# A change to a kernel

A Trainium2 kernel in raw Bass. Each change is traced through the code before it is run; then its result is given, and at the end why.

## The inputs

From the reference program:

~~~python
kernel_name = 'mk_gnn_preln_d4_gnn_r32_09e8a2'
~~~

The reference program's inputs, by name, type and shape:

~~~text
x: float32 [50000, 64]
src: int32 [50000]
dst: int32 [50000]
edge_attr_4: float32 [50000, 4]
edge_attr_5: float32 [50000, 5]
edge_weight: float32 [50000]
L0_gnn_W_lin: float32 [64, 128]
L0_gnn_b_lin: float32 [128]
L0_gnn_W_edge: float32 [5, 128]
L0_gnn_b_edge: float32 [128]
L0_gnn_att: float32 [1, 2, 128]
L0_gnn_bias: float32 [64]
L1_gnn_WM: float32 [4, 128, 64]
L1_gnn_bM: float32 [4, 64]
L1_gnn_WU: float32 [4, 1216, 64]
L1_gnn_bU: float32 [4, 64]
L1_gnn_gamma_t: float32 [4, 64]
L1_gnn_beta_t: float32 [4, 64]
L1_gnn_Wmix: float32 [4, 64, 64]
L1_gnn_bmix: float32 [4, 64]
L1_gnn_gamma_o: float32 [4, 64]
L1_gnn_beta_o: float32 [4, 64]
L2_gnn_W1: float32 [64, 64]
L2_gnn_W2: float32 [64, 64]
L3_gnn_weight: float32 [64, 64]
L3_gnn_bias: float32 [64]
~~~

## The kernel

This version passes the check below. Parts that the changes do not touch are left out, as marked.

~~~python
import numpy as np
import concourse.bass as bass
import concourse.mybir as mybir
from concourse.alu_op_type import AluOpType as ALU
from contextlib import ExitStack
F32 = mybir.dt.float32
BF16 = mybir.dt.bfloat16
I32 = mybir.dt.int32
ACT = mybir.ActivationFunctionType
AX = mybir.AxisListType
P = 128
N = 50000
E = 50000
D = 64
LAYERS = 4
TILES = 392
ROWS = TILES * P
HALF = TILES // 2
COLS = HALF * P
TB = 4
STEPS = TILES // TB
EB = TB * P
PAIRS = TB // 2
# ... lines 24 to 30 left out
NSCALE = 1.0 / float(np.sqrt(N))
S0W = 130
PAYW = 8
# ... lines 34 to 39 left out
class Link:
    def __init__(self, eng, sem, base=0, per=None):
        self.eng, self.sem, self.base, self.per, self.n = eng, sem, base, per, 0
    def __call__(self, ins):
        self.n += 1
        ins.then_inc(self.sem, 1)
        self.eng.wait_ge(self.sem, self.base + self.n)
    def end(self):
        assert self.per is None or self.n == self.per, (self.n, self.per)
# ... lines 49 to 55 left out
    def pair(self, name):
        return [self(name + "_0"), self(name + "_1")]
# ... lines 58 to 92 left out
def passed(eng, sems):
    eng.sem_inc(sems("passed"), 1)
def node_rows(table, g, q, n=PAIRS):
    return table.rearrange("(g q p) d -> g p q d", g=2, p=P)[g][:, bass.ds(q, n), :]
def program(nc, io, out):
    with ExitStack() as ctx:
        sems = Sems(nc)
        ctx.enter_context(sems.ctx)
        def dram(name, shape, dt=F32):
            return nc.dram_tensor(name, shape, dt, kind="Internal").ap()
        def sb(name, shape, dt=F32):
            return ctx.enter_context(nc.sbuf_tensor(name, shape, dt))
        K = {}
# ... lines 106 to 109 left out
        K["mask_src"] = dram("mask_src", [STEPS, 2 * EB], BF16)
        K["edge_of"] = dram("edge_of", [P, TILES], I32)
        K["pay_rows"] = dram("pay_rows", [ROWS, PAYW])
# ... lines 113 to 129 stand in the diff
        K["src_src"] = sb("src_src", [P, TILES], I32)
        K["end_dst"] = sb("end_dst", [P, HALF, 2], I32)
        K["end_src"] = sb("end_src", [P, HALF, 2], I32)
# ... lines 133 to 136 left out
        with PhaseSems(nc, "sort_", sems) as own:
            sort_edges(nc, K, own)
        with PhaseSems(nc, "mask_", sems) as own:
            masks(nc, K, own)
        with PhaseSems(nc, "deg_", sems) as own:
            degrees(nc, K, own)
        with PhaseSems(nc, "pay_", sems) as own:
# ... lines 144 to 157 left out
        with PhaseSems(nc, "end_", sems) as own:
            pna_end(nc, K, own)
        sum_edges(nc, K, sems, 0, K["table1"], "dst")
        with PhaseSems(nc, "hid_", sems) as own:
            conv_hidden(nc, K, own)
        sum_edges(nc, K, sems, 1, K["table2"], "dst")
        with PhaseSems(nc, "cou_", sems) as own:
            conv_out(nc, K, own)
        sum_edges(nc, K, sems, 2, K["table3"], "src")
# ... lines 167 to 176 stand in the diff
def start(nc, K, sems):
    io = K["io"]
    with nc.Block() as block:
        @block.sync
        def _(sp):
# ... lines 182 to 188 stand in the diff
        self.s = i * 2 + at
    def n(self, k=1):
        return self.rep * (self.steps * k) + self.i * (2 * k) + (self.at + 1) * k
    def slot(self, k=16):
        return self.rep * (self.steps // 2 * k) + self.i * k + (self.at // 2 + 1) * k
def pipeline(eng, sem, parts, rep=0, steps=STEPS):
    total = steps * sum(k for _, _, k in parts)
    lag = max(l for l, _, _ in parts)
    turns = (steps - lag) // 2
    per_turn = 2 * sum(k for _, _, k in parts)
    link = Link(eng, sem, rep * total)
    def time(t, i=0, inside=False):
        for l, part, k in parts:
            if inside or 0 <= t - l < steps:
                before = link.n
                part(Turn(rep, i, t - l, steps), link)
                assert link.n == before + k, (part, link.n - before, k)
    for t in range(lag):
        time(t)
    done = link.n
    with eng.Fori(0, turns) as i:
        link.base, link.n = rep * total + done + i * per_turn, 0
        time(lag, i, True)
        time(lag + 1, i, True)
    link.base, link.n = rep * total, done + turns * per_turn
    for t in range(lag + 2 * turns, steps + lag):
        time(t)
def sort_edges(nc, K, sems):
    io = K["io"]
    nblk = SORTF // P
    with ExitStack() as ctx:
        sb = lambda n, s, dt=F32: ctx.enter_context(nc.sbuf_tensor("sort_" + n, s, dt))
# ... lines 221 to 227 left out
        index = sb("index", [P, SORTF])
# ... lines 229 to 232 left out
        loaded, turned, to_turn = sems("sort_in"), sems("sort_turned"), sems("sort_to_turn")
# ... lines 234 to 332 left out
    io = K["io"]
    r = ROWS // EB
    with ExitStack() as ctx:
        sb = lambda n, s, dt=F32: ctx.enter_context(nc.sbuf_tensor("mask_" + n, s, dt))
# ... lines 337 to 340 left out
        loaded, ready, stored = sems("mask_in"), sems("mask_ready"), sems("mask_stored")
# ... lines 342 to 366 left out
def degrees(nc, K, sems):
    io = K["io"]
    with ExitStack() as ctx:
        sb = lambda n, s, dt=F32: ctx.enter_context(nc.sbuf_tensor("deg_" + n, s, dt))
        pb = lambda n: ctx.enter_context(nc.psum_tensor("deg_" + n, [P, 512], F32))
# ... lines 372 to 380 left out
        before, total = pb("before"), pb("total")
        deg = [sb("d0", [P, TILES]), sb("d1", [P, TILES])]
        degm, tmp, cum = sb("degm", [P, TILES]), sb("tmp", [P, TILES]), sb("cum", [P, TILES])
        tot = sb("tot", [P, TILES])
        loaded, hot, used, counted = sems("deg_in"), sems("deg_hot"), sems("deg_hot_free"), sems("deg_counted")
        ready, summed = sems("deg_ready"), sems("deg_summed")
        asked, rooted = sems("deg_asked"), sems("deg_rooted")
        by_pair = lambda t: t.rearrange("p (g q) -> p q g", g=2)
        with nc.Block() as block:
# ... lines 390 to 396 left out
            def _(dve):
# ... lines 398 to 409 left out
                with dve.Fori(0, TILES) as i:
                    for n in range(2):
                        dve.wait_ge(used, i * 2 + (n + 1))
# ... lines 413 to 419 left out
                for n, end in enumerate((K["end_dst"], K["end_src"])):
                    dve.wait_ge(summed, n + 1)
                    link(V.tensor_copy(tot[:], total[:, 0:TILES]))
# ... lines 423 to 429 stand in the diff
                link(V.tensor_scalar(K["has"][:], K["deg"][:], 1.0, None, ALU.min))
                link(V.tensor_copy(K["has_s"][:], by_pair(deg[1][:])))
# ... lines 432 to 438 left out
                link(V.tensor_scalar(degm[:], flat(K["deg"]), 1.0, None, ALU.max))
                link(V.tensor_scalar(tot[:], flat(K["deg"]), 1.0, None, ALU.add))
# ... lines 441 to 476 left out
    io = K["io"]
    with ExitStack() as ctx:
        sb = lambda n, s, dt=F32: ctx.enter_context(nc.sbuf_tensor("pay_" + n, s, dt))
        rows = sb("natural", [P, TILES, PAYW])
        dst = sb("dst", [P, TILES], I32)
        index = sb("index", [P, 2, TB], I32)
        got = sb("got", [P, 2, TB, PAYW])
        loaded, packed, put = sems("pay_in"), sems("pay_packed"), sems("pay_put")
        index_in, index_free = sems.pair("pay_index_in"), sems("pay_index_free")
        got_in, stored = sems.pair("pay_got"), sems.pair("pay_stored")
# ... lines 487 to 536 left out
        V = nc.vector
# ... lines 538 to 551 left out
def per_feature(v, n=TB):
    return v.unsqueeze(1).broadcast_to([P, n, v.shape[1]])
def attention_tables(nc, K, sems):
    io = K["io"]
    with ExitStack() as ctx:
        sb = lambda n, s, dt=F32: ctx.enter_context(nc.sbuf_tensor("att_" + n, s, dt))
        pb = lambda n, s: ctx.enter_context(nc.psum_tensor("att_" + n, s, F32))
        x, h_ = sb("x", [P, 2, PAIRS, 2, D]), sb("h", [P, 2, PAIRS, 2 * D])
        hT = sb("hT", [P, 2, PAIRS * P])
        w = sb("w", [P, 4 * D])
        bias, att = sb("bias", [P, 2 * D]), sb("att", [P, 2 * D])
        rows, prod = sb("rows", [P, 2, TB, 2 * D]), sb("prod", [P, TB, 2 * D])
        srow = sb("srow", [P, 2, TB, 2])
        psT, psR = pb("psT", [P, 2, 512]), pb("psR", [P, 2, TB * 2 * D])
        norm = Norm(sb, sems, "att_norm")
        loaded, x_in, x_used = sems("att_in"), sems.pair("att_x_in"), sems("att_x_used")
# ... lines 568 to 641 left out
def attention_edges(nc, K, sems):
    io = K["io"]
    with ExitStack() as ctx:
        sb = lambda n, s, dt=F32: ctx.enter_context(nc.sbuf_tensor("ate_" + n, s, dt))
        pb = lambda n, s: ctx.enter_context(nc.psum_tensor("ate_" + n, s, F32))
        w_edge, att, sel = sb("w_edge", [6, 2 * D]), sb("att", [P, 2]), sb("sel", [2, P])
        index = sb("index", [P, 2, TB], I32)
        pay = sb("pay", [P, 2, TB, PAYW])
        mask = sb("mask", [2, 2, 2, EB], BF16)
        got, gots = sb("got", [P, 2, TB, 2 * D]), sb("gots", [P, 2, TB, 2])
# ... lines 652 to 663 left out
        loaded = sems("ate_in")
        n_ = lambda name: sems("ate_" + name)
        index_in, pay_in, mask_in, got_in, stored = (sems.pair("ate_" + n) for n in
                                                     ("index_in", "pay_in", "mask_in", "got", "stored"))
        LINKS = 2 * 9
        with nc.Block() as block:
# ... lines 670 to 732 left out
            def _(act):
                S = nc.scalar
                S.preload_act_table(ACT.Exp)
                with act.Fori(0, STEPS // 2) as i:
                    for h in range(2):
# ... lines 738 to 748 left out
                        act.wait_ge(n_("back"), t.n())
                        act.wait_ge(stored[h], t.slot())
# ... lines 751 to 757 stand in the diff
            @block.vector
            def _(dve):
                V = nc.vector
                first = Link(dve, sems("ate_first"))
# ... lines 762 to 764 left out
                passed(dve, sems)
                with dve.Fori(0, STEPS // 2) as i:
                    link = Link(dve, sems("ate_link"), i * LINKS, LINKS)
# ... lines 768 to 789 left out
class Turned:
    def __init__(self, nc, sb, pb, sems, name, width=D):
        self.nc, self.width = nc, width
        self.hT = sb(name + "_hT", [P, 2, PAIRS * P])
        self.psT = pb(name + "_psT", [P, 2, 512])
        self.psR = pb(name + "_psR", [P, 2, max(512, TB * width)])
        self.ready, self.turned, self.copied, self.multiplied = (
            sems(name + "_" + n) for n in ("ready", "turned", "copied", "multiplied"))
    def product(self, h):
        return self.psR[:, h, 0:TB * self.width].rearrange("p (n c) -> p n c", n=TB)
    def tensor(self, pe, t, h_, ident, w):
# ... lines 801 to 804 left out
        last.then_inc(self.turned, 1)
        if w is not None:
            pe.wait_ge(self.copied, t.n())
            for k in range(PAIRS):
                last = nc.tensor.matmul(self.psR[:, h, k * 2 * self.width:(k + 1) * 2 * self.width],
                                        self.hT[:, h, k * P:(k + 1) * P], w[:], start=True, stop=True)
            last.then_inc(self.multiplied, 1)
    def scalar(self, act, t):
# ... lines 813 to 822 stand in the diff
def store_rows(act, table, rows, q, sem):
    for g in range(2):
        act.dma_start(node_rows(table, g, q), rows.rearrange("p (k g) c -> p k g c", g=2)[:, :, g, :]).then_inc(sem, 16)
def attention_nodes(nc, K, sems):
    io = K["io"]
    with ExitStack() as ctx:
        sb = lambda n, s, dt=F32: ctx.enter_context(nc.sbuf_tensor("atn_" + n, s, dt))
        pb = lambda n, s: ctx.enter_context(nc.psum_tensor("atn_" + n, s, F32))
        index, got = sb("index", [P, 2, TB], I32), sb("got", [P, 2, TB, S0W])
# ... lines 832 to 834 left out
        w, bias = sb("w", [P, 2 * D]), sb("bias", [P, D])
        rows = sb("msg_rows", [P, 2, TB, D])
        norm = Norm(sb, sems, "atn_norm")
        turn = Turned(nc, sb, pb, sems, "atn")
        loaded, x_in, got_in = sems("atn_in"), sems.pair("atn_x_in"), sems.pair("atn_got")
        stored, rows_ready, used = sems.pair("atn_stored"), sems("atn_rows_ready"), sems("atn_got_used")
        LINKS = 2 * (Norm.LINKS + 8)
        with nc.Block() as block:
            @block.sync
            def _(sp):
                sp.dma_start(w[:], io["w_top"][0]).then_inc(loaded, 16)
                sp.dma_start(bias[:], io["att_bias"]).then_inc(loaded, 16)
                with sp.Fori(0, STEPS // 2) as i:
                    for h in range(2):
                        t = Turn(0, i, h)
                        s = i * 2 + h
                        index_loads(nc, sp, K, sems, "atn", t, index[:].rearrange("p h (k g) -> p h k g", g=2), "end_src", s)
                        for g in range(2):
                            sp.dma_start(x[:, h, :, g, :], node_rows(io["x"], g, s * PAIRS)).then_inc(x_in[h], 16)
            @block.gpsimd
            def _(pool):
                with pool.Fori(0, STEPS // 2) as i:
                    for h in range(2):
                        gathers(nc, pool, sems, "atn", Turn(0, i, h), got, K["att_scan"],
                                index[:, h].rearrange("p (n o) -> p n o", o=1))
            @block.vector
            def _(dve):
                V = nc.vector
                dve.wait_ge(loaded, 32)
                first = Link(dve, sems("atn_first"))
                first(V.memset(norm.eps[:], EPS))
                first(V.tensor_scalar(half_has[:], K["has_s"][:], 0.5, None, ALU.mult))
                passed(dve, sems)
                with dve.Fori(0, STEPS // 2) as i:
                    link = Link(dve, sems("atn_link"), i * LINKS, LINKS)
# ... lines 870 to 911 left out
def pna_edges(nc, K, sems, rep):
    with ExitStack() as ctx:
        sb = lambda n, s, dt=F32: ctx.enter_context(nc.sbuf_tensor("pne_" + n, s, dt))
        pb = lambda n, s: ctx.enter_context(nc.psum_tensor("pne_" + n, s, F32))
        index, mask = sb("index", [P, 2, TB], I32), sb("mask", [P, 2, 2, EB], BF16)
# ... lines 917 to 921 left out
        n_ = lambda name: sems("pne_" + name)
        index_in, mask_in, got_in, stored = (sems.pair("pne_" + n) for n in ("index_in", "mask_in", "got", "stored"))
        ident = K["ident"]
        with nc.Block() as block:
# ... lines 926 to 932 stand in the diff
                                 K["mask_dst"][bass.ds(t.s, 1), :].broadcast_to([P, 2 * EB])).then_inc(mask_in[t.h], 16)
                pipeline(sp, None, [(0, loads, 0)], rep)
            @block.gpsimd
# ... lines 936 to 941 stand in the diff
                pipeline(pool, None, [(0, gathers_a, 0)], rep)
            @block.tensor
            def _(pe):
                def turn(t, link):
# ... lines 946 to 951 left out
                    last.then_inc(n_("turned"), 1)
# ... lines 953 to 961 left out
            def _(act):
                S = nc.scalar
                S.preload_act_table(ACT.Square)
                def square(t, link):
                    act.wait_ge(got_in[t.h], t.slot(16 * TB))
                    S.activation(z[:, t.h, :, 0:D], z[:, t.h, :, D:2 * D], ACT.Square).then_inc(n_("squared"), 1)
                def store(t, link):
                    act.wait_ge(stored[t.h], t.slot())
                    for b in range(2):
# ... lines 971 to 977 stand in the diff
            def _(dve):
                V = nc.vector
                first = Link(dve, sems("pne_first"), rep * 2)
                first(V.memset(sums[:], 0.0))
                first(V.memset(tops[:], 0.0))
                passed(dve, sems)
                def negate(t, link):
                    dve.wait_ge(got_in[t.h], t.slot(16 * TB))
                    V.tensor_scalar(z[:, t.h, :, 2 * D:3 * D], z[:, t.h, :, D:2 * D], -1.0, None, ALU.mult).then_inc(n_("negated"), 1)
                def scan(t, link):
                    dve.wait_ge(n_("turned"), t.n() + 2)
# ... lines 989 to 996 left out
def stores_done(nc, sems, which, rep):
    with nc.Block() as block:
        @block.sync
        def _(sp):
# ... lines 1001 to 1003 left out
            passed(sp, sems)
def pna_nodes(nc, K, sems, rep):
    io = K["io"]
    W = 3 * D
    with ExitStack() as ctx:
# ... lines 1009 to 1026 stand in the diff
            @block.sync
            def _(sp):
                lay = lambda a: a[bass.ds(rep, 1)].rearrange("o p c -> p (o c)")
                sp.dma_start(w_bot[:], lay(io["w_bot"])).then_inc(loaded, 16)
                sp.dma_start(w_own[:], lay(io["w_own"])).then_inc(loaded, 16)
                sp.dma_start(w_agg[:].rearrange("p c w -> p (c w)"), lay(io["w_agg"])).then_inc(loaded, 16)
                sp.dma_start(bM[:], lay(io["bM"])).then_inc(loaded, 16)
# ... lines 1034 to 1042 stand in the diff
                    gathers(nc, pool, sems, "pnn", t, got, K["pna_scan"], index[:, t.h].rearrange("p (n o) -> p n o", o=1))
                pipeline(pool, None, [(0, gather_scans, 0)], rep)
            @block.vector
# ... lines 1046 to 1053 stand in the diff
                def aggregate(t, link):
                    dve.wait_ge(got_in[t.h], t.slot(16 * TB))
                    dve.wait_ge(n_("agg_turned"), t.n(3))
                    link(V.tensor_tensor(mq[:], got[:, t.h, :, 0:2 * D], own(t, "inv", 2 * D), ALU.mult))
# ... lines 1058 to 1087 stand in the diff
                def copy_agg(t, link):
                    act.wait_ge(n_("multiplied"), t.n())
                    for c in range(3):
                        act.wait_ge(n_("agg_turned"), t.n(3) + (c + 4))
                        nc.scalar.copy(aggT[:, t.h, c, :], psT[:, c, :]).then_inc(n_("aggT"), 1)
                def keep_u(t, link):
# ... lines 1094 to 1112 stand in the diff
                        pe.wait_ge(n_("aggT"), t.n(3) + (c - 2))
                        for n in range(TB):
                            last = nc.tensor.transpose(psT[:, c, n * P:(n + 1) * P], agg[:, t.h, n, c * P:(c + 1) * P], ident[:])
# ... lines 1116 to 1121 stand in the diff
                        for c in range(3):
# ... lines 1123 to 1129 stand in the diff
                    pe.wait_ge(n_("u"), t.n())
                    pe.wait_ge(n_("u_kept"), t.n())
# ... lines 1132 to 1138 stand in the diff
    mv, mvr = sb("mv", [P, 2]), sb("mvr", [P, 2])
    raw, rawr = sb("raw", [P, 2]), sb("rawr", [P, 2])
# ... lines 1141 to 1143 left out
    loaded, summed, folded, asked, rooted = (sems(name + "_" + n) for n in ("in", "summed", "folded", "asked", "rooted"))
    with nc.Block() as block:
        @block.vector
        def _(dve):
            V = nc.vector
            dve.wait_ge(loaded, rep * 32 + 32)
            passed(dve, sems)
# ... lines 1151 to 1197 left out
def pna_mix(nc, K, sems, rep):
    io, U = K["io"], K["U"]
    C = PAIRS * P
    with ExitStack() as ctx:
        sb = lambda n, s, dt=F32: ctx.enter_context(nc.sbuf_tensor("mix_" + n, s, dt))
        pb = lambda n, s: ctx.enter_context(nc.psum_tensor("mix_" + n, s, F32))
        gamma, beta = sb("gamma", [P, 1]), sb("beta", [P, 1])
        scale, shift = feature_stats(nc, K, sems, rep, "mix", sb, pb, gamma, beta)
        w, ws, bias, moved = sb("w", [P, 2 * D]), sb("ws", [P, 2 * D]), sb("bias", [P, 1]), sb("moved", [P, 1])
        hT, y, z = sb("hT", [P, 2, C]), sb("y", [P, 2, C]), sb("z", [P, 2, C])
        psM, psB = pb("psM", [P, 2, 512]), pb("psB", [P, 512])
        n_ = lambda name: sems("mix_" + name)
        loaded, hT_in = n_("w_in"), sems.pair("mix_hT_in")
# ... lines 1211 to 1253 left out
                V.sem_inc(n_("scaled"), 1)
# ... lines 1255 to 1265 left out
def pna_out(nc, K, sems, rep):
    io, U = K["io"], K["U"]
    C = PAIRS * P
    with ExitStack() as ctx:
        sb = lambda n, s, dt=F32: ctx.enter_context(nc.sbuf_tensor("pno_" + n, s, dt))
        pb = lambda n, s: ctx.enter_context(nc.psum_tensor("pno_" + n, s, F32))
# ... lines 1272 to 1274 left out
        hT, y, hn = sb("hT", [P, 2, C]), sb("y", [P, 2, C]), sb("hn", [P, 2, C])
        rows = sb("msg_rows", [P, 2, TB, D])
        psR = pb("psR", [P, 2, 512])
        n_ = lambda name: sems("pno_" + name)
        loaded, hT_in, stored = n_("w_in"), sems.pair("pno_hT_in"), sems.pair("pno_stored")
# ... lines 1280 to 1328 left out
def pna_end(nc, K, sems):
    C = PAIRS * P
    with ExitStack() as ctx:
        sb = lambda n, s, dt=F32: ctx.enter_context(nc.sbuf_tensor("end_" + n, s, dt))
        pb = lambda n, s: ctx.enter_context(nc.psum_tensor("end_" + n, s, F32))
        hT, x1, x2 = sb("hT", [P, 2, C]), sb("x1", [P, 2, PAIRS, 2, D]), sb("x2", [P, 2, TB, D])
        hn, rows = sb("hn", [P, TB, D]), sb("rows", [P, 2, TB, D])
        psT = pb("psT", [P, 2, 512])
        norm = Norm(sb, sems, "end_norm")
        n_ = lambda name: sems("end_" + name)
        x_in, stored = sems.pair("end_x_in"), sems.pair("end_stored")
# ... lines 1340 to 1375 left out
                        V.sem_inc(n_("summed"), 1)
# ... lines 1377 to 1393 left out
def sum_edges(nc, K, sems, rep, table, order):
    by_src = order == "src"
    with ExitStack() as ctx:
        sb = lambda n, s, dt=F32: ctx.enter_context(nc.sbuf_tensor("sum%d_" % rep + n, s, dt))
# ... lines 1398 to 1407 left out
        with nc.Block() as block:
# ... lines 1409 to 1452 left out
            def _(dve):
# ... lines 1454 to 1457 left out
                with dve.Fori(0, STEPS // 2) as i:
                    link = Link(dve, link_sem, links_before + i * links, links)
                    for h in range(2):
# ... lines 1461 to 1465 left out
                        dve.wait_ge(n_("turned"), t.n() + 2)
# ... lines 1467 to 1471 left out
            def _(act):
                nc.scalar.preload_act_table(ACT.Square)
                with act.Fori(0, STEPS // 2) as i:
                    for h in range(2):
                        t = Turn(rep, i, h)
                        act.wait_ge(n_("back"), t.n())
# ... lines 1478 to 1484 stand in the diff
    io = K["io"]
    with ExitStack() as ctx:
        sb = lambda n, s, dt=F32: ctx.enter_context(nc.sbuf_tensor("hid_" + n, s, dt))
        pb = lambda n, s: ctx.enter_context(nc.psum_tensor("hid_" + n, s, F32))
        index, got = sb("index", [P, 2, TB], I32), sb("got", [P, 2, TB, D])
# ... lines 1490 to 1492 left out
        turn = Turned(nc, sb, pb, sems, "hid")
        n_ = lambda name: sems("hid_" + name)
        got_in, stored, loaded = sems.pair("hid_got"), sems.pair("hid_stored"), n_("in")
        LINKS = 2 * 2
        with nc.Block() as block:
            @block.sync
            def _(sp):
                sp.dma_start(w[:], io["w1"]).then_inc(loaded, 16)
                with sp.Fori(0, STEPS // 2) as i:
                    for h in range(2):
                        t = Turn(0, i, h)
                        index_loads(nc, sp, K, sems, "hid", t, index[:].rearrange("p h (k g) -> p h k g", g=2), "end_dst", i * 2 + h)
            @block.gpsimd
            def _(pool):
                with pool.Fori(0, STEPS // 2) as i:
                    for h in range(2):
                        gathers(nc, pool, sems, "hid", Turn(0, i, h), got, K["sum_scan"],
# ... lines 1510 to 1547 left out
def conv_out(nc, K, sems):
    io = K["io"]
    with ExitStack() as ctx:
# ... lines 1551 to 1558 left out
        turn = Turned(nc, sb, pb, sems, "cou")
# ... lines 1560 to 1562 left out
        got_in, stored, loaded, x_in = sems.pair("cou_got"), sems.pair("cou_stored"), n_("in"), sems.pair("cou_x_in")
        LINKS = 2 * (Norm.LINKS + 3)
        with nc.Block() as block:
            @block.sync
            def _(sp):
                sp.dma_start(w[:], io["w2"]).then_inc(loaded, 16)
                sp.dma_start(w3[:], io["w3"]).then_inc(loaded, 16)
                with sp.Fori(0, STEPS // 2) as i:
                    for h in range(2):
                        t = Turn(0, i, h)
                        index_loads(nc, sp, K, sems, "cou", t, index[:].rearrange("p h (k g) -> p h k g", g=2), "end_dst", i * 2 + h)
                        sp.wait_ge(n_("summed"), t.n())
                        for g in range(2):
                            sp.dma_start(x2[:, h, :, g, :], node_rows(K["x2"], g, (i * 2 + h) * PAIRS)).then_inc(x_in[h], 16)
            @block.gpsimd
            def _(pool):
                with pool.Fori(0, STEPS // 2) as i:
                    for h in range(2):
                        gathers(nc, pool, sems, "cou", Turn(0, i, h), got, K["sum_scan"],
# ... lines 1582 to 1639 left out
def last_nodes(nc, K, sems):
    io = K["io"]
    with ExitStack() as ctx:
        sb = lambda n, s, dt=F32: ctx.enter_context(nc.sbuf_tensor("fin_" + n, s, dt))
        index, got = sb("index", [P, 2, TB], I32), sb("got", [P, 2, TB, D])
        bias, x3, y = sb("bias", [P, D]), sb("x3", [P, 2, PAIRS, 2, D]), sb("y", [P, 2, TB, D])
        n_ = lambda name: sems("fin_" + name)
        got_in, stored, loaded, x_in = sems.pair("fin_got"), sems.pair("fin_stored"), n_("in"), sems.pair("fin_x_in")
        LINKS = 2 * 3
        with nc.Block() as block:
            @block.sync
            def _(sp):
                sp.dma_start(bias[:], io["last_bias"]).then_inc(loaded, 16)
                with sp.Fori(0, STEPS // 2) as i:
                    for h in range(2):
                        t = Turn(0, i, h)
                        index_loads(nc, sp, K, sems, "fin", t, index[:].rearrange("p h (k g) -> p h k g", g=2), "end_src", i * 2 + h)
                        for g in range(2):
                            sp.dma_start(x3[:, h, :, g, :], node_rows(K["x3"], g, (i * 2 + h) * PAIRS)).then_inc(x_in[h], 16)
            @block.gpsimd
            def _(pool):
                with pool.Fori(0, STEPS // 2) as i:
                    for h in range(2):
                        gathers(nc, pool, sems, "fin", Turn(0, i, h), got, K["sum_scan"],
                                index[:, h].rearrange("p (n o) -> p n o", o=1))
            @block.vector
            def _(dve):
                V = nc.vector
                dve.wait_ge(loaded, 16)
                with dve.Fori(0, STEPS // 2) as i:
                    link = Link(dve, n_("link"), i * LINKS, LINKS)
                    for h in range(2):
                        t = Turn(0, i, h)
                        dve.wait_ge(got_in[h], t.slot(16 * TB))
                        dve.wait_ge(x_in[h], t.slot(32))
# ... lines 1675 to 1693 left out
def layout(inputs):
# ... lines 1695 to 1702 left out
    a["src_sort"] = np.concatenate([g["src"], np.full(pad, PAD_KEY, np.int32),
                                    np.full(P * SORTF - ROWS, 57000, np.int32)]).reshape(P, SORTF)
    i = np.arange(P * SORTF).reshape(P, SORTF)
    a["sort_index"] = i.astype(np.float32)
# ... lines 1707 to 1712 stand in the diff
    tri = np.triu(np.ones((P, P), np.float32))
    sel = np.zeros((P, P), np.float32)
    sel[0, 0:D] = 1.0
    sel[1, D:] = 1.0
    zeros = lambda n: np.zeros((pad, n), np.float32)
# ... lines 1718 to 1729 left out
    wide = lambda v: np.ascontiguousarray(np.broadcast_to(v[:, None, :], (LAYERS, P, D)))
    twice = lambda v: np.ascontiguousarray(np.concatenate([v, v], 1)[:, :, None])
    top = both_halves(g["L1_gnn_WM"][:, :D])
    a["w_top"] = np.concatenate([top, top[:1]])
    a["w_bot"] = both_halves(g["L1_gnn_WM"][:, D:])
# ... lines 1735 to 1741 stand in the diff
        a[name] = twice(g["L1_gnn_" + name])
    a["w1"], a["w2"] = both_halves(g["L2_gnn_W1"]), both_halves(g["L2_gnn_W2"])
# ... lines 1744 to 1756 left out
~~~

## The check

Each version is built for the chip and then run in the instruction-level simulator with its race detector on. The run must end, and the outputs must be finite and agree with the reference within bounds. A version can fail by a data race, a semaphore race, a deadlock, NaN or inf, wrong values, a read of memory that it has not written, or a refusal by the build. The simulator fills memory that was never written with NaN and refuses most reads of bytes that still belong to an earlier tile. The race detector takes semaphore waits and drains, with what follows from them, as order. Queue order serves between TensorE's matmuls and transposes, except in the row-tile case below; on another engine it does not order a compute instruction's write after an earlier compute instruction's read, whatever the distance. It also counts as data races, when nothing orders them, two engines on one PSUM bank and 32-partition quadrant, reads included; two matmuls from different row tiles of one tiling mode into one bank and quadrant; and two Pool instructions in which different Q7 cores both read or both write the same 16 partitions, the cores being counted from each operand's start partition. A wait on an engine's compute instruction covers its earlier compute instructions. Most reads of SBUF or PSUM bytes last written under another tensor's name are refused, padding included.

## Change 1, to the kernel above

~~~diff
--- before.py
+++ after.py
@@ -113,17 +113,17 @@
         K["pay_sorted"] = dram("pay_sorted", [P, TILES * PAYW])
         K["att_table"] = dram("att_table", [ROWS, 2 * D])
         K["att_src"] = dram("att_src", [ROWS, 2])
-        K["att_scan"] = dram("att_scan", [ROWS, S0W])
+        K["att_scan"] = dram("att_scan", [ROWS + 1, S0W])
         K["x1"] = dram("x1", [ROWS, D])
         K["x2"] = dram("x2", [ROWS, D])
         K["x3"] = dram("x3", [ROWS, D])
         K["hT"] = dram("hT", [P, COLS])
         K["msg_table"] = dram("msg_table", [ROWS, D])
-        K["pna_scan"] = dram("pna_scan", [ROWS, 4 * D])
+        K["pna_scan"] = dram("pna_scan", [ROWS + 1, 4 * D])
         K["table1"] = dram("table1", [ROWS, D])
         K["table2"] = dram("table2", [ROWS, D])
         K["table3"] = dram("table3", [ROWS, D])
-        K["sum_scan"] = dram("sum_scan", [ROWS, D])
+        K["sum_scan"] = dram("sum_scan", [ROWS + 1, D])
         K["ident"] = sb("ident", [P, P])
         K["fold"] = sb("fold", [P, P])
         K["dst_src"] = sb("dst_src", [P, TILES], I32)
@@ -167,10 +167,10 @@
         with PhaseSems(nc, "fin_", sems) as own:
             last_nodes(nc, K, own)
 FREE_TWO = ("pay_index_free", "att_x_used", "att_h_turned", "ate_scored", "ate_scan_done", "atn_got_used",
-            "pne_turned", "pne_scanned", "pne_copied", "pnn_got_used", "pnn_multiplied", "mix_mixed", "mix_biased",
+            "pne_turned", "pne_scanned", "pne_copied", "pnn_got_used", "pnn_multiplied", "pnn_own", "mix_mixed", "mix_biased",
             "pno_made", "pno_rows", "end_summed", "sum_turned", "sum_scanned", "sum_copied", "hid_got_used",
             "cou_got_used", "cou_summed", "fin_got_used")
-FREE_ONE = {"pnn_own_used": 1, "pnn_product_used": 1, "pnn_u_kept": 1, "pnn_aggT": 3, "pnn_agg_turned": 6, "pnn_u_turned": 2}
+FREE_ONE = {"pnn_own_used": 2, "pnn_product_used": 1, "pnn_u_kept": 1, "pnn_aggT": 3, "pnn_agg_turned": 6, "pnn_u_turned": 2}
 FREE_DMA = {"pay_stored": 16, "att_stored": 64, "ate_stored": 16, "atn_stored": 80, "pne_stored": 16,
             "pno_stored": 48, "end_stored": 64, "sum_stored": 16, "hid_stored": 32, "cou_stored": 64,
             "fin_stored": 32}
@@ -182,7 +182,10 @@
             sp.dma_start(K["ident"][:], io["consts"][:, 0:P]).then_inc(sems("const_in"), 16)
             sp.dma_start(K["fold"][:], io["consts"][:, P:2 * P]).then_inc(sems("const_in"), 16)
             sp.dma_start(K["dst_src"][:], io["src_cols"]).then_inc(sems("const_in"), 16)
-            sp.wait_ge(sems("const_in"), 48)
+            for name in ("att_scan", "pna_scan", "sum_scan"):
+                table = K[name][ROWS:ROWS + 1, :]
+                sp.dma_start(table, io["zeros"][:, 0:table.shape[1]]).then_inc(sems("const_in"), 16)
+            sp.wait_ge(sems("const_in"), 96)
 class Turn:
     def __init__(self, rep, i, at, steps=STEPS):
         self.rep, self.i, self.at, self.steps, self.h = rep, i, at, steps, at % 2
@@ -423,7 +426,9 @@
                     link(V.tensor_tensor_scan(cum[:], ones[:], tot[:], 0.0, ALU.mult, ALU.add))
                     link(V.tensor_tensor(cum[:], cum[:], tot[:], ALU.subtract))
                     link(V.tensor_tensor(cum[:], cum[:], before[:, 0:TILES], ALU.add))
-                    link(V.tensor_scalar(cum[:], cum[:], -1.0, 0.0, ALU.add, ALU.max))
+                    link(V.tensor_scalar(tot[:], deg[n][:], 1.0, None, ALU.min))
+                    link(V.scalar_tensor_tensor(cum[:], cum[:], -1.0 - ROWS, tot[:], ALU.add, ALU.mult))
+                    link(V.tensor_scalar(cum[:], cum[:], float(ROWS), None, ALU.add))
                     link(V.tensor_copy(end[:], by_pair(cum[:])))
                     V.sem_inc(ready, 1)
                 link(V.tensor_copy(K["deg"][:], by_pair(deg[0][:])))
@@ -751,7 +756,7 @@
                         S.copy(out[:, h, :, 0:2 * D], psN[:]).then_inc(n_("out"), 1)
                         S.copy(out[:, h, :, 2 * D:S0W], psD[:, :, 0:2]).then_inc(n_("out"), 1)
                         act.wait_ge(n_("out"), t.n(2))
-                        act.dma_start(K["att_scan"].rearrange("(t p) c -> p t c", p=P)[:, bass.ds((i * 2 + h) * TB, TB), :],
+                        act.dma_start(K["att_scan"][0:ROWS, :].rearrange("(t p) c -> p t c", p=P)[:, bass.ds((i * 2 + h) * TB, TB), :],
                                       out[:, h]).then_inc(stored[h], 16)
                 for h in range(2):
                     act.wait_ge(stored[h], 16 + 16 * (STEPS // 2))
@@ -813,10 +818,11 @@
         act.wait_ge(self.turned, t.n())
         self.nc.scalar.copy(self.hT[:, t.h], self.psT[:, t.h, 0:PAIRS * P]).then_inc(self.copied, 1)
 def index_loads(nc, sp, K, sems, name, t, index, ends, s):
-    sp.wait_ge(sems(name + "_got_used"), t.n())
+    sp.wait_ge(sems.pair(name + "_got")[t.h], t.slot(16 * TB) - 16 * TB)
     sp.dma_start(index[:, t.h], K[ends][:, bass.ds(s * PAIRS, PAIRS), :]).then_inc(sems.pair(name + "_index_in")[t.h], 16)
 def gathers(nc, pool, sems, name, t, got, table, index):
     pool.wait_ge(sems.pair(name + "_index_in")[t.h], t.slot())
+    pool.wait_ge(sems(name + "_got_used"), t.n())
     passed(pool, sems)
     for n in range(TB):
         gather(pool, got[:, t.h, n, :], table, index[:, n]).then_inc(sems.pair(name + "_got")[t.h], 16)
@@ -926,7 +932,7 @@
             @block.sync
             def _(sp):
                 def loads(t, link):
-                    sp.wait_ge(n_("turned"), t.n())
+                    sp.wait_ge(got_in[t.h], t.slot(16 * TB) - 16 * TB)
                     sp.dma_start(index[:, t.h, :], K["dst_src"][:, bass.ds(t.s * TB, TB)]).then_inc(index_in[t.h], 16)
                     sp.wait_ge(n_("scanned"), t.n())
                     sp.dma_start(mask[:, t.h].rearrange("p a f -> p (a f)"),
@@ -936,6 +942,7 @@
             def _(pool):
                 def gathers_a(t, link):
                     pool.wait_ge(index_in[t.h], t.slot())
+                    pool.wait_ge(n_("turned"), t.n())
                     passed(pool, sems)
                     for j in range(TB):
                         gather(pool, z[:, t.h, j, D:2 * D], K["msg_table"], index[:, t.h, j:j + 1]).then_inc(got_in[t.h], 16)
@@ -971,7 +978,7 @@
                         act.wait_ge(n_("back"), t.n(2) + (b - 1))
                         S.copy(out[:, t.h, :, b * 2 * D:(b + 1) * 2 * D], psB[:, b]).then_inc(n_("copied"), 1)
                     act.wait_ge(n_("copied"), t.n(2) + 2)
-                    act.dma_start(K["pna_scan"].rearrange("(t p) c -> p t c", p=P)[:, bass.ds(t.s * TB, TB), :],
+                    act.dma_start(K["pna_scan"][0:ROWS, :].rearrange("(t p) c -> p t c", p=P)[:, bass.ds(t.s * TB, TB), :],
                                   out[:, t.h]).then_inc(stored[t.h], 16)
                 pipeline(act, None, [(0, square, 0), (1, store, 0)], rep)
             @block.vector
@@ -1009,18 +1016,18 @@
         sb = lambda n, s, dt=F32: ctx.enter_context(nc.sbuf_tensor("pnn_" + n, s, dt))
         pb = lambda n, s: ctx.enter_context(nc.psum_tensor("pnn_" + n, s, F32))
         index, got = sb("index", [P, 2, TB], I32), sb("got", [P, 2, TB, 4 * D])
-        hT = sb("hT", [P, 2, PAIRS * P])
+        hT, hT2 = sb("hT", [P, 2, PAIRS * P]), sb("hT2", [P, 2, PAIRS * P])
         w_bot, w_own, w_agg = sb("w_bot", [P, 2 * D]), sb("w_own", [P, 2 * D]), sb("w_agg", [P, 3, W])
-        bM, bU, tiny = sb("bM", [P, D]), sb("bU", [P, D]), sb("tiny", [P, 1])
-        mq, mm, m2 = sb("mq", [P, TB, 2 * D]), sb("mm", [P, TB, 2 * D]), sb("m2", [P, TB, D])
+        bM, bU, tiny = sb("bM", [P, D]), sb("bU", [P, 1]), sb("tiny", [P, 1])
+        mq, m2 = sb("mq", [P, TB, 2 * D]), sb("m2", [P, TB, D])
         base = sb("base", [P, TB, D])
         agg = sb("agg", [P, 2, TB, 6 * D])
         aggT = sb("aggT", [P, 2, 3, TB * P])
         u0, u1, u2 = sb("u0", [P, TB, D]), sb("u1", [P, TB, D]), sb("u2", [P, 2, PAIRS, 2 * D])
-        psO, psT = pb("psO", [P, 512]), pb("psT", [P, 3, 512])
+        psO, psT = pb("psO", [P, 2, 512]), pb("psT", [P, 3, 512])
         psH, psU = pb("psH", [P, TB, 256]), pb("psU", [P, 512])
         n_ = lambda name: sems("pnn_" + name)
-        loaded, got_in, hT_in = n_("in"), sems.pair("pnn_got"), sems.pair("pnn_hT_in")
+        loaded, got_in, hT_in, hT2_in = n_("in"), sems.pair("pnn_got"), sems.pair("pnn_hT_in"), sems.pair("pnn_hT2_in")
         ident, U = K["ident"], K["U"]
         agg_of = lambda t, a: agg[:, t.h, :, a * D:(a + 1) * D]
         with nc.Block() as block:
@@ -1034,9 +1041,12 @@
                 sp.dma_start(bU[:], lay(io["bU"])).then_inc(loaded, 16)
                 def loads(t, link):
                     index_loads(nc, sp, K, sems, "pnn", t, index[:].rearrange("p h (k g) -> p h k g", g=2), "end_dst", t.s)
+                    sp.wait_ge(n_("own"), t.n())
+                    sp.dma_start(hT[:, t.h], K["hT"][:, bass.ds(t.s * (PAIRS * P), PAIRS * P)]).then_inc(hT_in[t.h], 16)
+                def load_again(t, link):
                     sp.wait_ge(n_("multiplied"), t.n())
-                    sp.dma_start(hT[:, t.h], K["hT"][:, bass.ds(t.s * (PAIRS * P), PAIRS * P)]).then_inc(hT_in[t.h], 16)
-                pipeline(sp, None, [(0, loads, 0)], rep)
+                    sp.dma_start(hT2[:, t.h], K["hT"][:, bass.ds(t.s * (PAIRS * P), PAIRS * P)]).then_inc(hT2_in[t.h], 16)
+                pipeline(sp, None, [(0, loads, 0), (2, load_again, 0)], rep)
             @block.gpsimd
             def _(pool):
                 def gather_scans(t, link):
@@ -1046,8 +1056,10 @@
             def _(dve):
                 V = nc.vector
                 dve.wait_ge(loaded, rep * 80 + 80)
-                first = Link(dve, n_("first"), rep)
+                first = Link(dve, n_("first"), rep * 2)
                 first(V.memset(tiny[:], 1e-30))
+                first(V.tensor_scalar(bU[:], bU[:], NSCALE, None, ALU.mult))
+                V.sem_inc(n_("scaled"), 1)
                 passed(dve, sems)
                 def own(t, name, w=D):
                     return K[name][:, bass.ds(t.s * PAIRS, PAIRS), :].rearrange("p k g -> p (k g)").unsqueeze(2).broadcast_to([P, TB, w])
@@ -1058,30 +1070,31 @@
                     link(V.tensor_tensor(m2[:], mq[:, :, D:2 * D], mq[:, :, D:2 * D], ALU.mult))
                     link(V.tensor_tensor(m2[:], mq[:, :, 0:D], m2[:], ALU.subtract))
                     V.tensor_scalar(agg_of(t, 4), m2[:], 0.0, None, ALU.max).then_inc(n_("var"), 1)
-                    dve.wait_ge(n_("own"), t.n())
-                    link(V.tensor_tensor(base[:], psO[:, 0:TB * D].rearrange("p (n d) -> p n d", d=D), per_feature(bM[:]), ALU.add))
+                    dve.wait_ge(n_("own"), t.n() + 2)
+                    link(V.tensor_tensor(base[:], psO[:, t.h, 0:TB * D].rearrange("p (n d) -> p n d", d=D), per_feature(bM[:]), ALU.add))
                     V.sem_inc(n_("own_used"), 1)
-                    V.tensor_tensor(mm[:], got[:, t.h, :, 2 * D:4 * D], own(t, "has", 2 * D), ALU.mult).then_inc(n_("got_used"), 1)
                     link(V.tensor_tensor(base[:], base[:], own(t, "has"), ALU.mult))
                     link(V.tensor_tensor(agg_of(t, 0), mq[:, :, D:2 * D], base[:], ALU.add))
-                    V.tensor_tensor(agg_of(t, 1), mm[:, :, 0:D], base[:], ALU.add)
-                    V.tensor_tensor(agg_of(t, 2), base[:], mm[:, :, D:2 * D], ALU.subtract)
+                    V.tensor_tensor(agg_of(t, 1), got[:, t.h, :, 2 * D:3 * D], base[:], ALU.add)
+                    V.tensor_tensor(agg_of(t, 2), base[:], got[:, t.h, :, 3 * D:4 * D], ALU.subtract)
                     link(V.tensor_tensor(agg_of(t, 5), agg_of(t, 0), own(t, "deg"), ALU.mult))
                     V.sem_inc(n_("agg"), 1)
+                    V.sem_inc(n_("got_used"), 1)
                 def combine(t, link):
                     dve.wait_ge(n_("multiplied"), t.n() + 2)
                     dve.wait_ge(n_("u_turned"), t.n())
-                    V.tensor_tensor(u0[:], psH[:, :, 0:D], per_feature(bU[:]), ALU.add)
                     link(V.tensor_tensor(u1[:], psH[:, :, D:2 * D], own(t, "amp"), ALU.mult))
-                    link(V.scalar_tensor_tensor(u0[:], u0[:], NSCALE, u1[:], ALU.mult, ALU.add))
+                    link(V.scalar_tensor_tensor(u0[:], psH[:, :, 0:D], NSCALE, u1[:], ALU.mult, ALU.add))
                     link(V.tensor_tensor(u1[:], psH[:, :, 2 * D:3 * D], own(t, "att"), ALU.mult))
                     V.sem_inc(n_("product_used"), 1)
                     link(V.tensor_tensor(u2[:, t.h].rearrange("p k (g d) -> p (k g) d", g=2), u0[:], u1[:], ALU.add))
                     V.sem_inc(n_("u"), 1)
-                pipeline(dve, n_("link"), [(0, aggregate, 7), (2, combine, 4)], rep)
+                pipeline(dve, n_("link"), [(3, combine, 4), (0, aggregate, 7)], rep)
             @block.scalar
             def _(act):
                 nc.scalar.preload_act_table(ACT.Sqrt)
+                act.wait_ge(n_("scaled"), rep + 1)
+                passed(act, sems)
                 def root(t, link):
                     act.wait_ge(n_("var"), t.n())
                     nc.scalar.activation(agg_of(t, 3), agg_of(t, 4), ACT.Sqrt, bias=tiny[:]).then_inc(n_("std"), 1)
@@ -1094,19 +1107,20 @@
                     act.wait_ge(n_("u_turned"), t.n() + 2)
                     passed(act, sems)
                     nc.scalar.activation(U[:, bass.ds(t.s * (PAIRS * P), PAIRS * P)], psU[:, 0:PAIRS * P],
-                                         ACT.Identity).then_inc(n_("u_kept"), 1)
-                pipeline(act, None, [(0, root, 0), (0, copy_agg, 0), (3, keep_u, 0)], rep)
+                                         ACT.Identity, bias=bU[:]).then_inc(n_("u_kept"), 1)
+                pipeline(act, None, [(0, root, 0), (1, copy_agg, 0), (4, keep_u, 0)], rep)
             @block.tensor
             def _(pe):
                 pe.wait_ge(loaded, rep * 80 + 80)
                 passed(pe, sems)
-                def turn_agg(t, link):
+                def multiply_own(t, link):
                     pe.wait_ge(hT_in[t.h], t.slot())
                     pe.wait_ge(n_("own_used"), t.n())
                     for k in range(PAIRS):
-                        last = nc.tensor.matmul(psO[:, k * 2 * D:(k + 1) * 2 * D], hT[:, t.h, k * P:(k + 1) * P], w_bot[:],
+                        last = nc.tensor.matmul(psO[:, t.h, k * 2 * D:(k + 1) * 2 * D], hT[:, t.h, k * P:(k + 1) * P], w_bot[:],
                                                 start=True, stop=True)
                     last.then_inc(n_("own"), 1)
+                def turn_agg(t, link):
                     pe.wait_ge(n_("agg"), t.n())
                     pe.wait_ge(n_("std"), t.n())
                     for c in range(3):
@@ -1116,6 +1130,7 @@
                         last.then_inc(n_("agg_turned"), 1)
                 def multiply(t, link):
                     pe.wait_ge(n_("aggT"), t.n(3) + 3)
+                    pe.wait_ge(hT2_in[t.h], t.slot())
                     pe.wait_ge(n_("product_used"), t.n())
                     for n in range(TB):
                         k, g = n // 2, n % 2
@@ -1123,7 +1138,7 @@
                             last = nc.tensor.matmul(psH[:, n, 0:W], aggT[:, t.h, c, n * P:(n + 1) * P], w_agg[:, c, :],
                                                     start=(c == 0), stop=(c == 2))
                             if c == 0:
-                                nc.tensor.matmul(psH[:, n, 0:D], hT[:, t.h, k * P:(k + 1) * P], w_own[:, g * D:(g + 1) * D],
+                                nc.tensor.matmul(psH[:, n, 0:D], hT2[:, t.h, k * P:(k + 1) * P], w_own[:, g * D:(g + 1) * D],
                                                  start=False, stop=False)
                     last.then_inc(n_("multiplied"), 1)
                 def turn_u(t, link):
@@ -1132,7 +1147,7 @@
                     for k in range(PAIRS):
                         last = nc.tensor.transpose(psU[:, k * P:(k + 1) * P], u2[:, t.h, k, :], ident[:])
                     last.then_inc(n_("u_turned"), 1)
-                pipeline(pe, None, [(0, turn_agg, 0), (1, multiply, 0), (3, turn_u, 0)], rep)
+                pipeline(pe, None, [(0, multiply_own, 0), (1, turn_agg, 0), (2, multiply, 0), (4, turn_u, 0)], rep)
 def feature_stats(nc, K, sems, rep, name, sb, pb, gamma, beta):
     U = K["U"]
     stats, rest = sb("stats", [P, STATN, 6]), sb("rest", [P, 6])
@@ -1478,7 +1493,7 @@
                         act.wait_ge(stored[h], t.slot())
                         nc.scalar.copy(out[:, h], psB[:, h, 0:TB * D].rearrange("p (j d) -> p j d", d=D)).then_inc(n_("copied"), 1)
                         act.wait_ge(n_("copied"), t.n() + 2)
-                        act.dma_start(K["sum_scan"].rearrange("(t p) c -> p t c", p=P)[:, bass.ds((i * 2 + h) * TB, TB), :],
+                        act.dma_start(K["sum_scan"][0:ROWS, :].rearrange("(t p) c -> p t c", p=P)[:, bass.ds((i * 2 + h) * TB, TB), :],
                                       out[:, h]).then_inc(stored[h], 16)
         stores_done(nc, sems, [(stored, 16)], rep)
 def conv_hidden(nc, K, sems):
@@ -1707,6 +1722,7 @@
     bit = [(i >> k) & 1 for k in range(1, LEVELS + 1)]
     turn = [bit[0]] + [bit[k - 1] ^ bit[k] for k in range(1, LEVELS)]
     a["sort_signs"] = np.ascontiguousarray(np.stack([1.0 - 2.0 * t for t in turn], 1).astype(np.float32))
+    a["zeros"] = np.zeros((1, 4 * D), np.float32)
     a["minus_one"] = np.full((1, 1), -1.0, np.float32)
     eye = np.eye(P, dtype=np.float32)
     fold = np.tile(np.eye(D, dtype=np.float32), (2, 2))
@@ -1735,7 +1751,7 @@
     a["w_own"] = both_halves(g["L1_gnn_WU"][:, :D])
     agg = g["L1_gnn_WU"][:, D:].reshape(LAYERS, 3, 3, P, D)
     a["w_agg"] = np.ascontiguousarray(agg.transpose(0, 3, 2, 1, 4)).reshape(LAYERS, P, 9 * D)
-    a["bM"], a["bU"] = wide(g["L1_gnn_bM"]), wide(g["L1_gnn_bU"])
+    a["bM"], a["bU"] = wide(g["L1_gnn_bM"]), twice(g["L1_gnn_bU"])
     a["w_mix"] = both_halves(g["L1_gnn_Wmix"])
     a["b_mix"] = twice(g["L1_gnn_bmix"])
     for name in ("gamma_t", "beta_t", "gamma_o", "beta_o"):
~~~

### Trace

1. The hunks, in order.
- Scan tables `att_scan`, `pna_scan`, `sum_scan` grow to `ROWS + 1` rows.
- `FREE_TWO` gains `pnn_own`; `pnn_own_used` goes from 1 to 2.
- `start` writes row `ROWS` of the three tables from `io["zeros"]`; the `const_in` wait goes 48 to 96.
- `degrees` sends nodes without edges to index `ROWS`; it reuses `tot` and reads `deg[n]`.
- The `att_scan` store slices `[0:ROWS]`.
- `index_loads` waits on the `_got` pair instead of `_got_used`; `gathers` takes the `_got_used` wait.
- `pna_edges`: `loads` waits on `got_in`; `gathers_a` waits on `turned`; the `pna_scan` store is sliced.
- `pna_nodes` buffers: `hT2` added, `mm` removed, `bU` now [P,1], `psO` now two banks.
- `pna_nodes` SP, DVE, ACT and PE parts: `load_again`, `scaled`, a split-off `multiply_own`, new lags.
- The `sum_scan` store is sliced; `layout` adds `zeros` and makes `bU` with `twice`.

2. Zero rows. Six DMAs of 16 give 96, matching `sp.wait_ge(sems("const_in"), 96)`. Widths are 130, 256 and 64, all within `4 * D` = 256. Is row 50176 written before it is gathered? The write is waited for in `start`, and the three printed stores now cover only `[0:ROWS]`, so nothing overwrites it. The body of `gather` is left out, so a bounds check there cannot be read.

3. Index arithmetic. With degree 0: (cum − 1 − 50176)·0 + 50176 = 50176. With degree ≥ 1: cum − 1. Every value is far below 2^24, so fp32 is exact, as the Trainium skill states for VectorE. `tot` has been consumed by the linked subtract before it is rewritten, and each new instruction goes through `link`. The operands are SBUF tensors. Where `deg[n]` is first written is left out.

4. `pna_nodes` semaphores. `own` starts at 2. At s=0 the SP `hT` load needs 1, at s=1 it needs 2, and at s=2 it needs 3, which is multiply 0 done, so slot 0 has been read. DVE waits `t.n() + 2`: for s=0 that is 3, multiply 0 done. `own_used` starts at 2, so PE at s=2 needs 3, the base read of s=0, whose bank is `psO[:, 0]`. This matches two banks. `load_again` at s=2 needs `multiplied` ≥ 3 from a start of 2, so `hT2` slot 0 has been read. All of these close.

5. PSUM space. `psO` 2 banks, `psT` 3, `psH` 4·256·4 = 4096 bytes = 2 banks, `psU` 1: eight banks, exactly 16 KiB. It fits if no other PSUM tensor is alive, and none is printed as persistent.

6. Pipeline lags. DVE has lag 3: turns = 95//2 = 47, the prologue covers t=0..2, the loop t=3..96, the tail t=97..100. PE has lag 4: turns 47, the tail covers 98..101. The link counts hold: `aggregate` keeps seven, since the removed `mm` was unlinked, and `combine` keeps four, since the removed first add was unlinked. Can DVE, with `combine` first, block PE? At DVE time 3, `combine(0)` needs multiply 0, which needs `aggT` of 0, `agg` of 0 and `hT2` of 0. DVE has by then finished aggregates 0 to 2, so it moves. PE's `turn_u(0)` stands at its time 4, after `multiply_own(4)`, which needs `own_used` 5, meaning aggregate 2 done: satisfied. At DVE time 4, `combine(1)` needs `u_turned` 2, already met from its start of 2. No cycle appears.

7. `bU`. `twice` gives (4,128,1), so `lay` gives [P,1]; rows g·64+d match the transposed `psU`. DVE scales it by `NSCALE` in place under `first`, then increments `scaled`, and ACT waits `rep + 1`. (psH+bU)·NSCALE becomes psH·NSCALE plus the later bias: the same value. `scalar_tensor_tensor` has one PSUM input, which is legal.

8. `got` used without `has`. Nodes with no edges now gather zeros, and others have `has` = 1, so `agg` 1 and 2 are unchanged. `got_used` now comes after the linked `agg_of(t, 5)`; a wait on a compute instruction covers its engine's earlier compute instructions, so the unlinked reads of `got` are covered.

9. `pna_edges`. `index` at s=2 waits for `got_in[0]` ≥ 64, gathers of s=0 complete, so the index buffer is free. Pool takes `turned` before refilling `z`. The mask load keeps its own `scanned` wait.

10. `index_loads` dropped `sp.wait_ge(sems(name + "_got_used"), t.n())`. Index itself is safe, by the argument of step 9. But which SP loads after the call had relied on the dropped wait? In `conv_hidden` none follow in the loop. In `conv_out` the `x2` loads have their own `sp.wait_ge(n_("summed"), t.n())`. In `pna_nodes` the `hT` load has `own`. In `attention_nodes`, however, the call is followed directly by `sp.dma_start(x[:, h, :, g, :], node_rows(io["x"], g, s * PAIRS)).then_inc(x_in[h], 16)`, with no wait between.

11. Running that case. At s=0 and s=1 the new wait asks for 0, and x[0] and x[1] are loaded. At s=2 (i=1, h=0), `t.slot(64) - 64` = 64: SP goes on once the four gathers of s=0 have landed. It then starts the index DMA and two DMAs into `x[:, 0]`. What does that say about DVE? The gathers of s=0 needed only `got_used` ≥ 1, given by the starting 2, so nothing of DVE's turn 0. At s=4 the wait covers gathers of s=2, which needed `got_used` 3, i.e. turn 0; x[0] then holds turn 2. SP is thus always one slot use short.

12. Could another line close it? `x` has two slots and SP reuses x[h] every second step. `x_in` is only incremented by SP's own loads, and SP does not wait on it. The completion of the same gathers frees DVE to start turn 0 and SP to overwrite its `x`. So the refill is unordered against the turn 0 consumer, and even against the earlier fill. The consumer lines of `x` are left out, but two slots loaded every step with `x_in` serve only a later reader.

13. `last_nodes` has the same shape in print: DVE waits `got_in[h]`, then `x_in[h]`, `t.slot(32)`, while SP's `x3` loads follow `index_loads` alone. At s=2 `x3[:, 0]` is refilled while turn 0 may still read it.

14. Does it show as a semaphore race instead? The refill also increments `x_in[h]`, unordered with DVE's wait for 32 on it, so that reading is possible. The overwrite of the bytes is the more direct conflict and has no ordering on any schedule. Values may come out right or wrong by timing, but the detector does not need wrong values.

15. Forecast. The `pna_nodes` restructuring closes. The moved `got_used` wait also protected `x` and `x3`, which were left behind. `attention_nodes` meets this first, at its third step. A data race is expected, with a semaphore race on `x_in` as second choice.

Verdict before the run: it fails with a data race (chance of passing: 6 in 100).

### Result

The version failed with a data race.

~~~text
RaceCondition: Single-core race (core 0)
WRITE(atn_x) without proper synchronization with prior op WRITE(atn_x) that updates atn_x_in_0 to 16, but this WRITE only waited on atn_x_in_0 >= 0. Both are SDMA packets (numbered per (queue, engine) ring, over the whole run, in the order their producers registered them): prior is packets on HWDGE queue of SP (qSPDynamicHW) engines 0,1,2,3,4,5,6,7,8,9,10,11,12,13,14,15 (#719 on engine 0); current is packets on HWDGE queue of SP (qSPDynamicHW) engines 0,1,2,3,4,5,6,7,8,9,10,11,12,13,14,15 (#725 on engine 0): same ring (engine 0), but no packet from #719 up to (not including) #725 carries DMB o [cut]
Prior Instruction I-2184 :  SP DMACopy out=[dt.float32@atn_x_set:[[512, 128], [128, 2], [1, 64]], R64[SP_bcreg0_lo:SP_bcreg0_hi]] in=[dt.float32@in_x_set:R[SP_tmp_2182][[64, 128], [8192, 2], [1, 64]], R64[SP_bcreg0_lo:SP_bcreg0_hi]] queue=qSPDynamicHW mode=Copy oob_is_err=True cce_op=AluOpType.bypass single_packet=False ant_dge_precooked=True  update:S[atn_x_in_0]+=16
Current Instruction I-2184 :  SP DMACopy out=[dt.float32@atn_x_set:[[512, 128], [128, 2], [1, 64]], R64[SP_bcreg0_lo:SP_bcreg0_hi]] in=[dt.float32@in_x_set:R[SP_tmp_2182][[64, 128], [8192, 2], [1, 64]], R64[SP_bcreg0_lo:SP_bcreg0_hi]] queue=qSPDynamicHW mode=Copy oob_is_err=True cce_op=AluOpType.bypass single_packet=False ant_dge_precooked=True  update:S[atn_x_in_0]+=16
~~~

## Trying a fix

Steps 10 to 12 found it: the current WRITE(atn_x), #725, refills x[:, 0] behind #719 on one ring, having waited only for `atn_x_in_0 >= 0`. The repair restores the `got_used` wait before those loads, and before step 13's `x3` loads in `last_nodes`. The message is cut.

~~~diff
--- before.py
+++ after.py
@@ -856,4 +856,5 @@
                         s = i * 2 + h
                         index_loads(nc, sp, K, sems, "atn", t, index[:].rearrange("p h (k g) -> p h k g", g=2), "end_src", s)
+                        sp.wait_ge(used, t.n())
                         for g in range(2):
                             sp.dma_start(x[:, h, :, g, :], node_rows(io["x"], g, s * PAIRS)).then_inc(x_in[h], 16)
@@ -1670,4 +1671,5 @@
                         t = Turn(0, i, h)
                         index_loads(nc, sp, K, sems, "fin", t, index[:].rearrange("p h (k g) -> p h k g", g=2), "end_src", i * 2 + h)
+                        sp.wait_ge(n_("got_used"), t.n())
                         for g in range(2):
                             sp.dma_start(x3[:, h, :, g, :], node_rows(K["x3"], g, (i * 2 + h) * PAIRS)).then_inc(x_in[h], 16)
~~~

The version before the change passed with this same wait ahead of both loads, so each refill again follows DVE's turn two steps earlier, which had waited on `x_in`. The index load keeps its earlier start. No deadlock arises, because turn s needs only turn s - 2. The main risk is a second fault in the `pna_nodes` restructuring or in a left-out line, which this first race hid; its printed counts close. Chance of passing: 85 in 100.

The patched version passed the check.

The run confirms that the patched version, which was not run on a chip, clears the whole check. The patch cures the fault. SP issues in order, so the next step's index load now also stands behind this `got_used` wait, which asks for one DVE turn fewer than that load's own wait did before the change. No run tested the `x3` hunk alone. That DVE had waited on `x_in` is printed for `last_nodes` only; for `attention_nodes` the forecast guessed at left-out lines. Where DVE increments `got_used`, relative to its last read of `x` or `x3`, is left out for both.

## Why change 1 failed

The rule comes from the Trainium skill's page on DMA: on one ring a later DMA's write is not held behind an earlier DMA's write, and the order has to come from the first one's completion semaphore. The wait may be direct or, as here, on an engine that had itself waited for that completion.

Before the change, `sp.wait_ge(sems(name + "_got_used"), t.n())` inside `index_loads` protected the `x` and `x3` loads that follow the call as well as the index.

A chip can be harmed: no printed line holds the refill back from bytes that turn 0 may still read (not run; the reading lines are left out).

The trace in hindsight. Steps 10 to 12 decided it, and they hold. Recounted: `const_in` 6·16 = 96; turns (98−3)//2 = 47 and (98−4)//2 = 47; eight PSUM banks; link counts seven and four; gather wait 64 at s=2; `got_used` 3 for the gathers of s=2, which SP's wait at s=4 covers.

The failing run stopped at a data race, so step 14's semaphore race on `x_in` stayed unreported and unsettled for that version. Step 13's second fault, `x3`, was not reached either; the patched version has a wait on `got_used` there. Steps 2, 3 and 12 rested partly on left-out lines (`gather`, `deg`, the consumers of `x`). The patched version adds only two waits, so its pass shows that the rest of the change, the `pna_nodes` restructuring included, clears the check.

To carry over. When a wait inside a shared helper is moved or replaced, list at every call site the later instructions of that engine that relied on it, and find for each refilled slot what orders the refill after the slot's last reader, whether a wait on that reader or one that follows from it.
